# A change to a kernel

A Trainium2 kernel in raw Bass. Each change is traced through the code before it is run; then its result is given, and at the end why.

## The inputs

From the reference program:

~~~python
kernel_name = 'mk_xattn_ffn_d1_seqx_r4_b34ea5'
~~~

The reference program's inputs, by name, type and shape:

~~~text
x: float32 [8, 256, 256]
ctx_1024: float32 [8, 77, 256]
L0_xattn_ln_gamma: float32 [256]
L0_xattn_ln_beta: float32 [256]
L0_xattn_w_q: float32 [256, 1024]
L0_xattn_w_kv: float32 [256, 2048]
L0_xattn_w_out: float32 [1024, 256]
L0_xattn_b_out: float32 [256]
L0_xattn_gate: float32 [1]
L0_ffn_w_gate: int32 [768, 256]
L0_ffn_w_up: int32 [768, 256]
L0_ffn_w_down: int32 [256, 768]
~~~

## The kernel

This version passes the check below. Parts that the changes do not touch are left out, as marked.

~~~python
from contextlib import ExitStack
import concourse.bass as bass
from concourse import mybir
F32 = mybir.dt.float32
F32R = mybir.dt.float32r
I32 = mybir.dt.int32
ACT = mybir.ActivationFunctionType
ALU = mybir.AluOpType
AXIS_X = mybir.AxisListType.X
P = 128
BANK = 512
HEADS = 16
EPS = 1e-5
RSQRT_SEED = 0x5F3759DF
HOISTED = 2
PE_ORDER = "S2 S3 T0 T1 X1T XT V0 G0 G1 T2 G2 G3 T3 G4 V1 G5 S0 S1 O0 O1 D0 D1".split()
DVE_ORDER = "M2 M3 LN1 Z2 LN X1 Z3 O0 H0 H1 H2 H3 H4 O1 H5 M0 Z0 R0 M1 R1 AG Y0 Y1 Z1".split()
ACT_ORDER = "Ta E2 C0 C1 X1 E3 X O0 t0 t1 h0 C2 t2 h1 t3 C3 h2 h3 t4 O1 Tb t5 h4 E0 h5 E1".split()
POOL_ORDER = "P2 B X P3 h0 h1 Ta h2 h3 h4 h5 Tb P0 LN P1".split()
SP_ORDER = "RES LN V OUT".split()
PE_START = "v0 v2 v1 XT v3 v4 v5 FL S0 v6 S1 v7 v8 v9".split()
ACT_START = "Ta X v3 v2 v1 v5 v4 Tb v6 E0 E1 WO".split()
DVE_START = "F0 LN v0 F2 B0 F1 B2 B1 BC BR M0 M1 Z0 v7 v8 v9 Z1".split()
POOL_START = "XS Ta X Tb P0 P1 WO".split()
ACT_TS = "1 3 4 6 7".split()
WARM_UP = (8, 12, 18, 6)
STATS_PER_JOB = 2
EXACT = 4096.0
QUANT = 1.0 / 127.0
def xattn_ffn_kernel(nc, x, ctx_in, ln_gamma, ln_beta, w_q, w_kv, w_out, b_out, gate,
                     w_gate, w_up, w_down, out):
    B, S, D = x.shape
    K = ctx_in.shape[1]
    INNER = w_q.shape[1]
    DH = INNER // HEADS
    HID = w_gate.shape[0]
    DC = D // P
    NT = S // P
    IC = INNER // P
    FC = HID // P
    HK = HEADS * K
    HG = HEADS // 2
    HB = HG // 2
    CR = B * K
    RC = (CR + P - 1) // P
    HALF = B // 2
    HC = HALF * K
    SCALE = DH ** -0.5
    NU = 2 * NT
    GK = HG * K
    BK = HB * K
    Q = NT * P
    WP = 4
    VS = 4
    LN_STEPS = 3 + 12
    X_STEPS = 4 + 12
    assert HB * K <= BANK and DC == 2 and NT == 2 and 2 * DH == P and RC == VS + 1 and K <= P
    x_dram = x.rearrange("b (t p) d -> p b t d", p=P)
    out_dram = out.rearrange("b (t p) d -> p b t d", p=P)
    ctx_rows = ctx_in.rearrange("b k d -> (b k) d")
    v_scratch = nc.dram_tensor("v_scratch", (CR, INNER), F32, kind="Internal").ap()
    whole, weights_in, parts_in, before_loop = ExitStack(), ExitStack(), ExitStack(), ExitStack()
    with whole:
        def sem(name):
            return whole.enter_context(nc.semaphore(name))
        def sb(name, shape, dt=F32, where=whole):
            return where.enter_context(nc.sbuf_tensor(name, shape, dt))
        wo_hi = sb("wo_hi", [P, IC, D], F32R)
        wo_lo = sb("wo_lo", [P, IC, D], F32R)
        wv_hi = wo_hi[:].rearrange("p i d -> p (i d)").rearrange("p (c n) -> p c n", c=DC)
        wv_lo = wo_lo[:].rearrange("p i d -> p (i d)").rearrange("p (c n) -> p c n", c=DC)
# ... lines 72 to 82 left out
        inexact = sb("inexact", [1, 1], I32)
        x_ln = sb("x_ln", [P, NT, D])
        x_hat = sb("x_hat", [P, NT, D])
        with weights_in:
            wv_raw = sb("wv_raw", [P, DC, INNER], where=weights_in)
            wqt_hi = sb("wqt_hi", [P, IC, D], F32R, where=weights_in)
            stats1 = sb("stats1", [P, 2, 6], where=weights_in)
# ... lines 90 to 96 left out
        with parts_in:
            ctx_raw = sb("ctx_raw", [P, RC, D], where=parts_in)
            wk_raw = sb("wk_raw", [P, DC, INNER], where=parts_in)
            wk_hi = sb("wk_hi", [P, DC, INNER], F32R, where=parts_in)
            wk_lo = sb("wk_lo", [P, DC, INNER], F32R, where=parts_in)
            wq_raw = sb("wq_raw", [P, DC, INNER], where=parts_in)
        t_all = sb("t_all", [P, DC, B, HK])
        with before_loop:
            wqt_lo = sb("wqt_lo", [P, IC, D], F32R, where=before_loop)
            kt_hi = sb("kt_hi", [P, IC, CR], F32R, where=before_loop)
            kt_lo = sb("kt_lo", [P, IC, CR], F32R, where=before_loop)
            sb("gap", [P, 160 + 2 * IC * D], where=before_loop)
            wg_raw = sb("wg_raw", [P, FC, D], where=before_loop)
            wu_raw = sb("wu_raw", [P, FC, D], where=before_loop)
            wd_raw = sb("wd_raw", [P, DC, HID], where=before_loop)
            ct_hi = sb("ct_hi", [P, DC, CR], F32R, where=before_loop)
# ... lines 113 to 120 left out
        total = sb("total", [P, NU, HG])
        v = sb("v", [K, INNER])
        with ExitStack() as after_t:
            v_out = sb("v_out", [P, VS, INNER], where=after_t)
            wo_raw = sb("wo_raw", [P, IC, D], where=after_t)
        pt = sb("pt", [K, HG, Q])
        o_hi = sb("o_hi", [P, IC, Q], F32R)
        o_lo = sb("o_lo", [P, IC, Q], F32R)
        with ExitStack() as raw_read:
            wu_t = sb("wu_t", [P, DC, HID], where=raw_read)
# ... lines 131 to 136 left out
        with ExitStack() as v_made:
            sb("slot", [P, NT, D], where=v_made)
            wg_t = sb("wg_t", [P, DC, HID], where=v_made)
        stream = sb("stream", [P, 2, NT, D])
        tanh_g = sb("tanh_g", [P, 2, Q])
        hid = sb("hid", [P, 2, Q])
        stats = sb("stats", [P, NT, 6])
        mv = sb("mv", [P, NT, 2])
        var_eps = sb("var_eps", [P, NT])
        half_var = sb("half_var", [P, NT])
        rstd = sb("rstd", [P, NT])
        tmp = sb("tmp", [P, NT])
        spare = sb("spare", [P, 1])
        spare_pool = sb("spare_pool", [P, NT])
        ps = whole.enter_context(nc.psum_tensor("ps", [P, 8, BANK], F32))
        ps_s = ps[:, 0:4, :].rearrange("p (u r) n -> p u r n", u=2)
        ps_p = ps[:, 4:6, :]
        ps_m = ps[:, 6:8, :]
        s_in = {n: sem(f"in_{n}") for n in "ctx wq wv wo wg wu wd small".split()}
        s_wk = [sem(f"in_wk_{i}") for i in range(WP)]
        s_xs = [sem(f"x_for_stats_{i}") for i in range(2)]
        s_vfirst, s_vrest = sem("v_first_rows_stored"), sem("v_other_rows_stored")
        s_ident0, s_ident = sem("ident_zeroed"), sem("ident_ready")
        s_job = sem("job_done")
        s_act, s_dve = sem("job_copied_by_act"), sem("job_copied_by_dve")
        s_wkh, s_wkl = sem("wk_hi_ready"), sem("wk_lo_ready")
        s_wvh, s_wvl = sem("wv_hi_ready"), sem("wv_lo_ready")
        s_woh, s_wol = sem("wo_hi_ready"), sem("wo_lo_ready")
        s_float = [sem(f"{n}_made_float") for n in ("wg", "wu", "wd")]
        s_large = [sem(f"largest_of_{n}") for n in ("wg", "wu", "wd")]
        s_row, s_rows = sem("largest_of_a_partition"), sem("largest_of_partitions_transposed")
        s_flag = sem("inexact_flag_step")
        s_wf = [sem(f"{n}_in_place") for n in ("wg", "wu", "wd")]
        s_tgate, s_bias = sem("tanh_gate_ready"), sem("bias_ready")
        s_stat, s_aggr, s_ln = sem("x_stats_done"), sem("x_aggr_done"), sem("x_norm_step")
        xln_in, xres_in, v_in, y_out = sem("xln_in"), sem("xres_in"), sem("v_in"), sem("y_out")
        scores_done, pt_done, pv_done = sem("scores_done"), sem("pt_done"), sem("pv_done")
        xt_done, x2t_done, gu_done = sem("xt_done"), sem("x2t_done"), sem("gu_done")
# ... lines 175 to 188 left out
        def last_user(b, name):
            at = shared.index(name) - 2
            while at >= 0:
                n, k = shared[at], int(shared[at][1]) if shared[at][1].isdigit() else 0
                if n == "XT" and not (isinstance(b, int) and b >= B - 1):
                    return xn_done, DC * (b + 2)
# ... lines 195 to 198 left out
                if not (isinstance(b, int) and b == 0):
# ... lines 200 to 203 left out
                    if n[0] == "D":
                        return y_done, NT * (b - 1) + k + 1
                at -= 2
            return None
        def wait(eng, s, value):
            if isinstance(value, int) and value <= 0:
                return
            eng.wait_ge(s, value)
        jobs = [("ctx", r) for r in range(RC)]
        for step in "k0 k1 k2 w0 w1 k3 k4 w2 w3 k5 k6 k7".split():
            jobs += [("k" if step[0] == "k" else "wq", int(step[1:]))]
        jobs += [("t", i, n, c) for i in range(IC) for n in range(2) for c in range(DC)]
        first_t, last_t = jobs.index(("t", 0, 0, 0)), len(jobs) - 1
        first_v = len(jobs)
        jobs += [("v", r, n) for r in range(RC) for n in range(2)]
        last_v = len(jobs) - 1
        first_f = len(jobs)
        stand_in = {n: first_f + i for i, n in enumerate(m for m in PE_ORDER if m == "X1T" or m[0] in "GD")}
        copied_at = {"X1" if n == "X1T" else ("H" if n[0] == "G" else "Y") + n[1]: m for n, m in stand_in.items()}
        jobs += [(w, f) for w in ("wg", "wu", "wd") for f in range(FC // 2)]
        other = 6 + 1 - bank["XT"]
        def banks_of(n):
            j = jobs[n]
            if j[0] == "ctx":
                return [j[1]]
            if j[0] == "k":
                at = 2 * ((j[1] + 1) % 3)
                return [at, at + 1]
            if j[0] == "wq":
                return [6 + j[1] % 2]
            if j[0] == "t":
                at = 2 * ((n - first_t) % 4)
                return [at, at + 1]
            if j[0] == "v":
                return [(4, 5, other)[(n - first_v) % 3]]
            return [6 + bank[{m: n for n, m in stand_in.items()}[n]]]
        def job_of(token):
            if token[0] == "v":
                return first_v + int(token[1:])
        act_t = {first_t + i for i in range(4 * IC) if str(i % 8) in ACT_TS}
        both = [n for n in range(first_t)]
        act_jobs = both + sorted(act_t) + [job_of(s) for s in ACT_START if job_of(s) is not None]
        dve_jobs = both + [n for n in range(first_t, first_v) if n not in act_t]
        dve_jobs += [job_of(s) for s in DVE_START if job_of(s) is not None]
        dve_jobs += [copied_at[s] for s in DVE_ORDER if s in copied_at]
        by_act = {n: i + 1 for i, n in enumerate(act_jobs)}
        by_dve = {n: i + 1 for i, n in enumerate(dve_jobs)}
        holder, before = {}, []
        for n in range(len(jobs)):
            before.append(sorted({holder[k] for k in banks_of(n) if k in holder}))
            holder.update({k: n for k in banks_of(n)})
        def evacuated(eng, n):
            if n in by_act:
                eng.wait_ge(s_act, by_act[n])
            if n in by_dve:
                eng.wait_ge(s_dve, by_dve[n])
        turn_parity = [0]
        def residual_of(b, ago=0):
            return stream[:, (turn_parity[0] + ago) % 2]
        def last(b):
            return isinstance(b, int) and b == B
        def gate_up_psum(b, f):
            return ps[:, f, :] if last(b) else ps_m[:, bank[f"G{f}"], :]
        def rows(r):
            return min(P, CR - r * P)
        def psum_of(n):
            j, b = jobs[n], banks_of(n)[0]
            if j[0] == "ctx":
                return ps[:, b, 0:DC * P].rearrange("p (c r) -> p c r", c=DC)[:, :, 0:rows(j[1])]
            if j[0] == "v":
                return ps[0:rows(j[1]), b, :]
            if j[0] == "k":
                return ps[:, b:b + 2, 0:HC]
            if j[0] == "t":
                return ps[:, b:b + 2, 0:HC].rearrange("p e (b k) -> p e b k", k=K)
            return ps[:, b, :].rearrange("p (c r) -> p c r", c=2)
        def target(n):
            j = jobs[n]
            if j[0] == "v":
                return v_out[0:rows(j[1]), j[1] % VS, j[2] * BANK:(j[2] + 1) * BANK]
            if j[0] == "wg":
                return wg_t[:, :, j[1] * 2 * P:(j[1] + 1) * 2 * P]
            if j[0] == "wu":
                return wu_t[:, :, j[1] * 2 * P:(j[1] + 1) * 2 * P]
            if j[0] == "wd":
                return wd_t[:, 2 * j[1]:2 * j[1] + 2, :]
            return t_all[:, j[3], j[2] * HALF:(j[2] + 1) * HALF,
                         2 * j[1] * K:2 * (j[1] + 1) * K].rearrange("p b (e k) -> p e b k", e=2)
        def parts(n):
            j = jobs[n]
            if j[0] == "ctx":
                cols = slice(j[1] * P, j[1] * P + rows(j[1]))
                return [(psum_of(n), ct_hi[:, :, cols], ct_lo[:, :, cols])]
            if j[0] == "k":
                return [(psum_of(n), kt_hi[:, j[1], :].rearrange("p (n c) -> p n c", n=2),
                         kt_lo[:, j[1], :].rearrange("p (n c) -> p n c", n=2))]
            pairs = slice(2 * j[1], 2 * j[1] + 2)
            return [(psum_of(n), wqt_hi[:, pairs, :], wqt_lo[:, pairs, :])]
        def rsqrt(step, carry, r, v, half, tmp):
            tt = nc.gpsimd.tensor_tensor
            n = v.shape[1]
            step(tt(half, v, consts[:, 1, 0:n], ALU.mult))
            carry()
            step(nc.gpsimd.tensor_scalar(r.bitcast(I32), v.bitcast(I32), -0.5, RSQRT_SEED, ALU.mult, ALU.add))
            for _ in range(3):
                step(tt(tmp, r, r, ALU.mult))
                step(tt(tmp, tmp, half, ALU.mult))
                step(tt(tmp, tmp, consts[:, 2, 0:n], ALU.add))
                step(tt(r, tmp, r, ALU.mult))
        def start(order, stages):
            for name in order:
                part, fn, *args = stages.get(name, (None, None))
                if part == "start":
                    fn(*args)
                elif part == "next":
                    fn(0, *args)
                else:
                    stages["job"](job_of(name))
        def batches(eng, order, stages):
            def body(b, now=True, ffn=True, nxt=True, parity=1):
                turn_parity[0] = b % 2 if isinstance(b, int) else parity
                for name in order:
                    part, fn, *args = stages[name]
                    if part == "now" and now:
                        fn(b, *args)
                    if part == "ffn" and ffn:
                        fn(b, *args)
                    if part == "ffn" and not ffn and "fill" in stages:
                        stages["fill"](name)
                    if part == "next" and nxt:
                        fn(b + 1, *args)
# ... lines 335 to 338 left out
            body(B - 1, nxt=False)
            body(B, now=False, nxt=False)
        block = whole.enter_context(nc.Block())
        @block.sync
        def _(sp):
            def weights_in_place(i):
                for f in range(FC // 2):
                    evacuated(sp, first_f + i * FC // 2 + f)
                sp.dma_start((wg, wu, wd)[i][:].bitcast(F32), (wg_t, wu_t, wd_t)[i][:]).then_inc(s_wf[i], 16)
            def load_res(b):
                if isinstance(b, int) and b == 0:
                    sp.wait_ge(s_job, last_v + 1)
                if isinstance(b, int) and b == 1:
                    sp.wait_ge(s_wf[0], 16)
                if not (isinstance(b, int) and b < 2):
                    sp.wait_ge(y_out, 16 * (b - 1))
                sp.dma_start(residual_of(b), x_dram[:, b]).then_inc(xres_in, 16)
            def load_ln(n):
                wait(sp, xhat_done, NT * n)
                sp.dma_start(x_ln[:], x_dram[:, n]).then_inc(xln_in, 16)
            def store(b):
                sp.wait_ge(y_done, NT * b)
                sp.dma_start(out_dram[:, b - 1], residual_of(b, 1)).then_inc(y_out, 16)
            def load_v(n):
                if isinstance(n, int) and n == 1:
                    weights_in_place(0)
                    weights_in_place(1)
                    sp.wait_ge(s_vrest, 16 * (RC - 1))
                wait(sp, pv_done, NU * n)
                sp.dma_start(v[:], v_scratch.rearrange("(b k) n -> b k n", k=K)[n]).then_inc(v_in, 16)
                if isinstance(n, int) and n == 1:
                    weights_in_place(2)
            sp.dma_start(ctx_raw[:, 0:RC - 1, :],
                         ctx_rows[0:(RC - 1) * P, :].rearrange("(r p) d -> p r d", p=P)).then_inc(s_in["ctx"], 16)
            sp.dma_start(ctx_raw[0:rows(RC - 1), RC - 1, :], ctx_rows[(RC - 1) * P:CR, :]).then_inc(s_in["ctx"], 16)
            w_kv_rows = w_kv.rearrange("(c p) n -> p c n", p=P)
            for i in range(WP):
                cols = slice(i * INNER // WP, (i + 1) * INNER // WP)
                sp.dma_start(wk_raw[:, :, cols], w_kv_rows[:, :, cols]).then_inc(s_wk[i], 16)
                if i == 0:
                    sp.dma_start(wq_raw[:], w_q.rearrange("(c p) n -> p c n", p=P)).then_inc(s_in["wq"], 16)
            sp.dma_start(wv_raw[:], w_kv_rows[:, :, INNER:2 * INNER]).then_inc(s_in["wv"], 16)
            for name, raw, w in (("wg", wg_raw, w_gate), ("wu", wu_raw, w_up), ("wd", wd_raw, w_down)):
                sp.dma_start(raw[:].bitcast(I32), w.rearrange("(r p) n -> p r n", p=P)).then_inc(s_in[name], 16)
            for b in range(B - 1, -1, -1):
                if b < B - 2:
                    sp.wait_ge(s_stat, NT * (B - 2 - b))
                sp.dma_start((x_hat if b % 2 else x_ln)[:], x_dram[:, b]).then_inc(xln_in if b == 0 else s_xs[b % 2], 16)
            sp.wait_ge(s_job, last_t + 1)
            sp.dma_start(wo_raw[:], w_out.rearrange("(i p) n -> p i n", p=P)).then_inc(s_in["wo"], 16)
            for r in range(RC):
                for n in range(2):
                    evacuated(sp, first_v + 2 * r + n)
                sp.dma_start(v_scratch[r * P:r * P + rows(r), :],
                             v_out[0:rows(r), r % VS, :]).then_inc(s_vfirst if r == 0 else s_vrest, 16)
                if r == 1:
                    sp.wait_ge(s_vfirst, 16)
                    load_v(0)
            batches(sp, SP_ORDER, {"RES": ("now", load_res), "LN": ("next", load_ln),
                                   "OUT": ("ffn", store), "V": ("next", load_v)})
            sp.wait_ge(y_out, 16 * B)
        @block.tensor
        def _(pe):
            mm = nc.tensor.matmul
            def job(n):
                j = jobs[n]
                kind = j[0]
                for m in before[n]:
# ... lines 407 to 415 left out
                if kind == "k":
                    i = j[1]
                    if i == 0:
                        evacuated(pe, RC - 1)
                    if i % (IC // WP) == 0:
                        pe.wait_ge(s_wkl, i // (IC // WP) + 1)
                    ws = slice(i * P, (i + 1) * P)
                    for n2 in range(2):
                        cols = slice(n2 * HC, (n2 + 1) * HC)
                        for c in range(DC):
                            mm(o[:, n2, :], wk_hi[:, c, ws], ct_hi[:, c, cols], start=c == 0, stop=False)
                            mm(o[:, n2, :], wk_hi[:, c, ws], ct_lo[:, c, cols], start=False, stop=False)
                            ins = mm(o[:, n2, :], wk_lo[:, c, ws], ct_hi[:, c, cols], start=False, stop=c == DC - 1)
                if kind == "wq":
                    if j[1] == 0:
                        pe.wait_ge(s_in["wq"], 16)
                    for a in range(2):
                        i = 2 * j[1] + a
                        for c in range(DC):
                            ins = nc.tensor.transpose(o[:, a, c * P:(c + 1) * P],
                                                      wq_raw[:, c, i * P:(i + 1) * P], ident[:])
                if kind == "t":
                    i, half, c = j[1:]
                    if half == 0 and c == 0:
                        evacuated(pe, jobs.index(("k", i)))
                        evacuated(pe, jobs.index(("wq", i // 2)))
                    cols = slice(half * HC, (half + 1) * HC)
                    ws = slice(c * P, (c + 1) * P)
# ... lines 444 to 458 left out
                if kind in ("wg", "wu", "wd"):
# ... lines 460 to 464 left out
                    for a in range(2):
                        for c in range(2):
# ... lines 467 to 470 left out
                            else:
                                raw = wg_raw if kind == "wg" else wu_raw
                                ins = nc.tensor.transpose(o[:, c, a * P:(a + 1) * P],
                                                          raw[:, 2 * j[1] + a, c * P:(c + 1) * P], ident[:])
                ins.then_inc(s_job, 1)
            def warm_up(at, times):
                for _ in range(times):
                    mm(ps[:, at, 0:P], ident[:], ident[:], start=True, stop=True)
            def transpose_largest():
                pe.wait_ge(s_row, 1)
                evacuated(pe, last_t - 2)
                nc.tensor.transpose(ps[0:1, 3, 0:P], largest_row[:], ident[:]).then_inc(s_rows, 1)
            pe.wait_ge(s_ident, 1)
            warm_up(7, WARM_UP[0])
            pe.wait_ge(s_in["ctx"], 32)
            for n in range(first_v):
                job(n)
                if n == RC - 1:
                    warm_up(7, WARM_UP[1])
            def claim(b, name):
                if isinstance(b, int) and b < 0:
                    return
                user = last_user(b, name)
                if user:
                    pe.wait_ge(*user)
# ... lines 496 to 531 left out
            def values(b, g):
                pe.wait_ge(pt_copied, 8 * b + 4 * g + 4)
                if g == 0:
                    pe.wait_ge(v_in, 16 * (b + 1))
                for i in range(2):
                    for pair in range(2):
                        for e in range(2):
                            h = 4 * i + 2 * pair + e
                            gh = g * HG + h
                            ins = mm(ps_p[e * DH:(e + 1) * DH, i, pair * Q:(pair + 1) * Q],
                                     v[:, gh * DH:(gh + 1) * DH], pt[:, h, :], start=True, stop=True)
                    ins.then_inc(pv_done, 1)
            def transpose_x(n):
                pe.wait_ge(xhat_done, NT * (n + 1))
                if isinstance(n, int) and n == 0:
                    evacuated(pe, last_t)
                claim(n - 1, "XT")
                for c in range(DC):
                    for t in range(NT):
                        ins = nc.tensor.transpose(ps_m[:, bank["XT"], c * Q + t * P:c * Q + (t + 1) * P],
                                                  x_hat[:, t, c * P:(c + 1) * P], ident[:])
                ins.then_inc(xt_done, 1)
            def transpose_x1(b):
                if last(b):
                    warm_up(0, WARM_UP[2])
                pe.wait_ge(x1hat_done, NT * b)
                for c in range(DC):
                    for t in range(NT):
                        ins = nc.tensor.transpose(ps_m[:, bank["X1T"], c * Q + t * P:c * Q + (t + 1) * P],
                                                  x1_hat[:, t, c * P:(c + 1) * P], ident[:])
                ins.then_inc(x2t_done, 1)
                if last(b):
                    warm_up(0, WARM_UP[3])
            def whole(ap, general):
                return ap.bitcast(F32) if general else ap
# ... lines 567 to 582 left out
            def last_down(general):
                for f in range(FC):
                    pe.wait_ge(hlo_done, FC * (B - 1) + f + 1)
                    for t in range(NT):
                        o = ps_m[:, bank[f"D{t}"], 0:D]
                        ts = slice(t * P, (t + 1) * P)
                        mm(o, whole(h_hi[:, f, ts], general), whole(wd[:, f, :], general), start=f == 0, stop=False)
                        ins = mm(o, whole(h_lo[:, f, ts], general), whole(wd[:, f, :], general), start=False, stop=f == FC - 1)
                        if f == FC - 1:
                            ins.then_inc(down_done, 1)
# ... lines 593 to 609 left out
            def project(b, t):
# ... lines 611 to 617 left out
                ts = slice(t * P, (t + 1) * P)
                for i in range(IC):
                    mm(o, o_hi[:, i, ts], wo_hi[:, i, :], start=i == 0, stop=False)
                    mm(o, o_hi[:, i, ts], wo_lo[:, i, :], start=False, stop=False)
                    ins = mm(o, o_lo[:, i, ts], wo_hi[:, i, :], start=False, stop=i == IC - 1)
                ins.then_inc(proj_done, 1)
            def stages_of(general):
                stages = {"X1T": ("ffn", transpose_x1), "XT": ("next", transpose_x)}
                for u in range(NU):
                    stages[f"S{u}"] = ("next" if u < HOISTED else "now", scores, u)
                    stages[f"T{u}"] = ("now", transpose_probs, u // NT, u % NT)
                for t in range(NT):
# ... lines 630 to 645 left out
        def _(act):
            act.dma_start(gamma[:], ln_gamma.rearrange("(c p) -> p c", p=P),
                          allow_slow_non_contiguous=True).then_inc(s_in["small"], 16)
            act.dma_start(beta[:], ln_beta.rearrange("(c p) -> p c", p=P),
                          allow_slow_non_contiguous=True).then_inc(s_in["small"], 16)
            act.dma_start(tgate[:], gate.rearrange("(a n) -> a n", a=1).to_broadcast([P, 1])).then_inc(s_in["small"], 16)
            act.dma_start(bias[:], b_out.rearrange("(a n) -> a n", a=1).to_broadcast([P, D])).then_inc(s_in["small"], 16)
            def copy(n):
                act.wait_ge(s_job, n + 1)
                if n < first_t:
                    for part in parts(n):
                        ins = nc.scalar.copy(part[1], part[0])
                    ins.then_inc(s_act, 1)
                else:
                    if jobs[n][0] == "v" and jobs[n][1] == VS:
                        act.wait_ge(s_vfirst, 16)
                    nc.scalar.copy(target(n), psum_of(n)).then_inc(s_act, 1)
            def wk_part(i):
                cols = slice(i * INNER // WP, (i + 1) * INNER // WP)
                act.wait_ge(s_wk[i], 16)
                nc.scalar.copy(wk_hi[:, :, cols], wk_raw[:, :, cols]).then_inc(s_wkh, 1)
            def wout_hi():
                act.wait_ge(s_in["wo"], 16)
                act.wait_ge(s_job, last_v + 1)
                nc.scalar.copy(wo_hi[:], wo_raw[:]).then_inc(s_woh, 1)
            for n in act_jobs:
                if n < first_v:
                    copy(n)
                if jobs[n] == ("ctx", RC - 1):
                    for i in range(WP // 2):
                        wk_part(i)
                if jobs[n][0] == "k" and jobs[n][1] < WP // 2:
                    wk_part(jobs[n][1] + WP // 2)
                if n == first_t - 1:
                    act.wait_ge(s_in["small"], 64)
                    nc.scalar.activation(tgate[:], tgate[:], ACT.Tanh).then_inc(s_tgate, 1)
            def exponentials(b, u):
                act.wait_ge(sub_done, NU * b + u + 1)
                nc.scalar.activation(probs[:, u, :], probs[:, u, :], ACT.Exp, scale=SCALE).then_inc(exp_done, 1)
            def copy_pt(b, g, t):
                for q in range(2):
                    m = 4 * g + 2 * t + q
                    act.wait_ge(pt_done, 8 * b + m + 1)
                    if t == 0 and q == 0:
                        wait(act, pv_done, NU * b + 2 * g)
                        if isinstance(b, int) and b == 0 and g == 0:
                            act.wait_ge(s_vrest, 16 * (RC - 1))
                    nc.scalar.copy(pt[:, q * HB:(q + 1) * HB, t * P:(t + 1) * P],
                                   ps_p[0:K, m % 2, :].rearrange("k (h q) -> k h q", h=HB)).then_inc(pt_copied, 1)
            def copy_o(b, g):
                for i in range(2):
                    n = 2 * g + i
                    act.wait_ge(pv_done, NU * b + n + 1)
                    if n == 0:
                        wait(act, proj_done, NT * b)
                    nc.scalar.copy(o_hi[:, 2 * n:2 * n + 2, :],
                                   ps_p[:, i, :].rearrange("p (i q) -> p i q", i=2)).then_inc(ohi_done, 1)
            def split_t(n, g):
                if isinstance(n, int) and n == 0:
                    act.wait_ge(s_job, last_t + 1)
                    act.wait_ge(s_dve, max(by_dve[m] for m in by_dve if m <= last_t))
                    act.wait_ge(s_act, max(by_act[m] for m in by_act if m <= last_t))
                if not (isinstance(n, int) and n == 0):
                    act.wait_ge(scores_done, NU * (n - 1) + NT * (g + 1))
                    act.wait_ge(tlo_done, 2 * (n - 1) + g + 1)
                nc.scalar.copy(t_hi[:, :, g * GK:(g + 1) * GK],
                               t_all[:, :, n, g * GK:(g + 1) * GK]).then_inc(thi_done, 1)
            def affine_x(n):
                act.wait_ge(xt_done, n + 1)
                if not (isinstance(n, int) and n == 0):
                    act.wait_ge(xnhi_done, n)
                    act.wait_ge(xnlo_done, n)
                for c in range(DC):
                    nc.scalar.activation(xn[:, c, :], ps_m[:, bank["XT"], c * Q:(c + 1) * Q], ACT.Identity,
                                         scale=gamma[:, c:c + 1], bias=beta[:, c:c + 1]).then_inc(xn_done, 1)
                act.wait_ge(xn_done, DC * (n + 1))
                if not (isinstance(n, int) and n == 0):
                    act.wait_ge(scores_done, NU * n)
                nc.scalar.copy(xn_hi[:], xn[:]).then_inc(xnhi_done, 1)
            def split_x2(b):
                act.wait_ge(x2t_done, b)
                nc.scalar.copy(x2_hi[:], ps_m[:, bank["X1T"], :].rearrange("p (c q) -> p c q", c=DC)).then_inc(x2hi_done, 1)
            def tanh(b, f):
                act.wait_ge(gu_done, FC * (b - 1) + f + 1)
                if f >= 2:
                    act.wait_ge(gated, FC * (b - 1) + f - 1)
                nc.scalar.activation(tanh_g[:, f % 2, :], gate_up_psum(b, f)[:, 0:Q], ACT.Tanh,
                                     scale=QUANT / 2).then_inc(tanh_done, 1)
            def split_h(b, f):
                act.wait_ge(hid_done, FC * (b - 1) + f + 1)
                nc.scalar.copy(h_hi[:, f, :], hid[:, f % 2, :]).then_inc(hhi_done, 1)
# ... lines 737 to 750 left out
        def _(pool):
# ... lines 752 to 757 left out
            for i in range(WP):
                cols = slice(i * INNER // WP, (i + 1) * INNER // WP)
                pool.wait_ge(s_wkh, i + 1)
                nc.gpsimd.tensor_tensor(wk_lo[:, :, cols], wk_raw[:, :, cols], wk_hi[:, :, cols].bitcast(F32),
                                        ALU.subtract).then_inc(s_wkl, 1)
            pool.wait_ge(s_in["wv"], 16)
            nc.gpsimd.tensor_copy(wv_hi, wv_raw[:]).then_inc(s_wvh, 1)
            pool.wait_ge(s_wvh, 1)
            nc.gpsimd.tensor_tensor(wv_lo, wv_raw[:], wv_hi.bitcast(F32), ALU.subtract).then_inc(s_wvl, 1)
            steps = [0]
            def step(ins):
                steps[0] += 1
                ins.then_inc(s_ln, 1)
                if steps[0] < X_STEPS:
                    pool.wait_ge(s_ln, steps[0])
            def nothing():
                pass
            def x_scales():
                pool.wait_ge(consts_set, 3)
                pool.wait_ge(s_aggr, B * NT)
                tt = nc.gpsimd.tensor_tensor
                step(nc.gpsimd.tensor_copy(mean1[:], mv1[:, :, 0]))
                step(nc.gpsimd.tensor_scalar(var1[:], mv1[:, :, 1], 1.0 + EPS, EPS * EPS, ALU.mult, ALU.add))
                rsqrt(step, nothing, rstd1[:], var1[:], half1[:], tmp1[:])
                assert steps[0] == X_STEPS
            def wout_lo():
                pool.wait_ge(s_woh, 1)
                nc.gpsimd.tensor_tensor(wo_lo[:], wo_raw[:], wo_hi[:].bitcast(F32), ALU.subtract).then_inc(s_wol, 1)
            def normalise(b, u):
                pool.wait_ge(rec_done, NU * b + u + 1)
                p = probs[:, u, :].rearrange("p (h k) -> p h k", k=K)
                nc.gpsimd.tensor_tensor(p, p, total[:, u, :].unsqueeze(2).to_broadcast([P, HG, K]),
                                        ALU.mult).then_inc(probs_done, 1)
            def split_t(n, g):
                pool.wait_ge(thi_done, 2 * n + g + 1)
                cols = slice(g * GK, (g + 1) * GK)
                nc.gpsimd.tensor_tensor(t_lo[:, :, cols], t_all[:, :, n, cols], t_hi[:, :, cols].bitcast(F32),
                                        ALU.subtract).then_inc(tlo_done, 1)
            def split_xn(n):
                pool.wait_ge(xnhi_done, n + 1)
                nc.gpsimd.tensor_tensor(xn_lo[:], xn[:], xn_hi[:].bitcast(F32), ALU.subtract).then_inc(xnlo_done, 1)
            def split_h(b, f):
                pool.wait_ge(hhi_done, FC * (b - 1) + f + 1)
                nc.gpsimd.tensor_tensor(h_lo[:, f, :], hid[:, f % 2, :], h_hi[:, f, :].bitcast(F32),
                                        ALU.subtract).then_inc(hlo_done, 1)
# ... lines 803 to 807 left out
                def step(ins):
                    done[0] += 1
                    ins.then_inc(ln_step, 1)
                    if done[0] < LN_STEPS:
                        pool.wait_ge(ln_step, LN_STEPS * b + done[0])
                def carry():
                    nc.gpsimd.tensor_tensor(spare_pool[:], consts[:, 0, 0:NT], consts[:, 1, 0:NT], ALU.mult)
# ... lines 815 to 817 left out
            def bias_x(b):
                if isinstance(b, int) and b == 0:
                    pool.wait_ge(s_bias, 1)
                pool.wait_ge(xres_in, 16 * (b + 1))
                nc.gpsimd.tensor_tensor(residual_of(b), residual_of(b), bias[:].unsqueeze(1).to_broadcast([P, NT, D]),
                                        ALU.add).then_inc(xres_biased, 1)
            stages = {"Ta": ("next", split_t, 0), "Tb": ("next", split_t, 1), "B": ("now", bias_x),
                      "X": ("next", split_xn), "LN": ("now", norm_scale)}
            for u in range(NU):
                stages[f"P{u}"] = ("next" if u < HOISTED else "now", normalise, u)
            for f in range(FC):
                stages[f"h{f}"] = ("ffn", split_h, f)
# ... lines 830 to 833 left out
        def _(dve):
            def copy(n):
                dve.wait_ge(s_job, n + 1)
                if n < first_t:
                    dve.wait_ge(s_act, by_act[n])
                    for psum, hi, lo in parts(n):
                        ins = nc.vector.tensor_tensor(lo, psum, hi.bitcast(F32), ALU.subtract)
                    ins.then_inc(s_dve, 1)
                else:
                    if jobs[n][0] == "v" and jobs[n][1] == VS:
                        dve.wait_ge(s_vfirst, 16)
                    nc.vector.tensor_copy(target(n), psum_of(n)).then_inc(s_dve, 1)
            def stat(i):
                b, t = B - 1 - i // NT, i % NT
                if b == 0:
                    dve.wait_ge(xln_in, 16)
                else:
                    dve.wait_ge(s_xs[b % 2], 16 * ((B - b - 1) // 2 + 1))
                if i >= 2:
                    dve.wait_ge(s_aggr, i - 1)
                nc.vector.bn_stats(stats1[:, i % 2, :], (x_hat if b % 2 else x_ln)[:, t, :]).then_inc(s_stat, 1)
                dve.wait_ge(s_stat, i + 1)
                nc.vector.bn_aggr(mv1[:, NT * b + t, :], stats1[:, i % 2, :]).then_inc(s_aggr, 1)
            def to_float(i):
                name, raw = (("wg", wg_raw), ("wu", wu_raw), ("wd", wd_raw))[i]
                dve.wait_ge(s_in[name], 16)
                nc.vector.tensor_copy(raw[:], raw[:].bitcast(I32)).then_inc(s_float[i], 1)
            def largest_weight(i):
                dve.wait_ge(s_float[i], 1)
                raw = (wg_raw, wu_raw, wd_raw)[i]
                nc.vector.tensor_reduce(largest[:, i:i + 1], raw[:].rearrange("p a b -> p (a b)"), AXIS_X, ALU.max,
                                        apply_absolute_value=True).then_inc(s_large[i], 1)
            def largest_of_partition():
                for s in s_large:
                    dve.wait_ge(s, 1)
                nc.vector.reduce_max(largest_row[:], largest[:], AXIS_X).then_inc(s_row, 1)
            def exactness():
                dve.wait_ge(s_rows, 1)
                nc.vector.reduce_max(largest_of_all[:], ps[0:1, 3, 0:P], AXIS_X).then_inc(s_flag, 1)
                dve.wait_ge(s_flag, 1)
                nc.vector.tensor_scalar(inexact[:], largest_of_all[:], EXACT, None, ALU.is_gt).then_inc(s_flag, 1)
            stats_at = 0
            for n in dve_jobs:
                if n < first_v:
                    copy(n)
                if first_t <= n < first_v:
                    for _ in range(STATS_PER_JOB):
                        if stats_at < B * NT:
                            stat(stats_at)
                            stats_at += 1
                if n == first_t - 1:
                    dve.wait_ge(s_tgate, 1)
                    nc.vector.tensor_scalar(bias[:], bias[:], tgate[:, 0:1], None, ALU.mult).then_inc(s_bias, 1)
            def maxima(b, u):
                dve.wait_ge(scores_done, NU * b + u + 1)
                s = ps_s[:, u % 2, :, 0:BK].rearrange("p r (h k) -> p r h k", k=K)
                if not (isinstance(b, int) and b == 0):
                    dve.wait_ge(sub_done, NU * (b - 1) + u + 1)
                nc.vector.reduce_max(top[:, u, :].rearrange("p (r h) -> p r h", r=2), s, AXIS_X).then_inc(max_done, 1)
                dve.wait_ge(max_done, NU * b + u + 1)
                if not (isinstance(b, int) and b == 0):
                    dve.wait_ge(pt_done, 8 * (b - 1) + 2 * (u + 1))
# ... lines 896 to 899 left out
            def sums(b, u):
                dve.wait_ge(exp_done, NU * b + u + 1)
                if not (isinstance(b, int) and b == 0):
                    dve.wait_ge(probs_done, NU * (b - 1) + u + 1)
                nc.vector.reduce_sum(total[:, u, :], probs[:, u, :].rearrange("p (h k) -> p h k", k=K),
                                     AXIS_X).then_inc(sum_done, 1)
                dve.wait_ge(sum_done, NU * b + u + 1)
                nc.vector.reciprocal(total[:, u, :], total[:, u, :]).then_inc(rec_done, 1)
            def split_o(b, g):
                for i in range(2):
                    n = 2 * g + i
                    dve.wait_ge(ohi_done, NU * b + n + 1)
                    if n == 0:
                        wait(dve, proj_done, NT * b)
                        if isinstance(b, int) and b == 0:
                            dve.wait_ge(s_wol, 1)
                    nc.vector.tensor_tensor(o_lo[:, 2 * n:2 * n + 2, :],
                                            ps_p[:, i, :].rearrange("p (i q) -> p i q", i=2),
                                            o_hi[:, 2 * n:2 * n + 2, :].bitcast(F32), ALU.subtract).then_inc(olo_done, 1)
            def split_x2(b):
                dve.wait_ge(x2hi_done, b)
                nc.vector.tensor_tensor(x2_lo[:], ps_m[:, bank["X1T"], :].rearrange("p (c q) -> p c q", c=DC),
                                        x2_hi[:].bitcast(F32), ALU.subtract).then_inc(x2lo_done, 1)
            def hidden(b, f):
                n = FC * (b - 1) + f
                dve.wait_ge(tanh_done, n + 1)
                if f >= 2:
                    dve.wait_ge(hlo_done, n - 1)
                nc.vector.scalar_tensor_tensor(hid[:, f % 2, :], tanh_g[:, f % 2, :], 1.0,
                                               gate_up_psum(b, f)[:, 0:Q], ALU.add, ALU.mult).then_inc(gated, 1)
                dve.wait_ge(gated, n + 1)
                nc.vector.tensor_tensor(hid[:, f % 2, :], hid[:, f % 2, :], gate_up_psum(b, f)[:, Q:2 * Q],
                                        ALU.mult).then_inc(hid_done, 1)
            def normalise_x(n):
                if isinstance(n, int) and n == 0:
                    dve.wait_ge(s_ln, X_STEPS)
                dve.wait_ge(xln_in, 16 * (n + 1))
                if not (isinstance(n, int) and n == 0):
                    dve.wait_ge(xt_done, n)
                for t in range(NT):
                    col = NT * n + t
                    at = slice(col, col + 1) if isinstance(n, int) else bass.ds(col, 1)
                    nc.vector.tensor_scalar(x_hat[:, t, :], x_ln[:, t, :], mean1[:, at], rstd1[:, at],
                                            ALU.subtract, ALU.mult).then_inc(xhat_done, 1)
            def result(b, t):
                dve.wait_ge(down_done, NT * (b - 1) + t + 1)
                x1 = residual_of(b, 1)[:, t, :]
                nc.vector.scalar_tensor_tensor(x1, ps_m[:, bank[f"D{t}"], 0:D], 0.5 * QUANT ** 3, x1, ALU.mult, ALU.add).then_inc(y_done, 1)
            def residual(b, t):
                dve.wait_ge(proj_done, NT * b + t + 1)
                if t == 0:
                    dve.wait_ge(xres_biased, b + 1)
                x1 = residual_of(b)[:, t, :]
                nc.vector.scalar_tensor_tensor(x1, ps_m[:, bank[f"O{t}"], 0:D], tgate[:, 0:1], x1,
                                               ALU.mult, ALU.add).then_inc(x1_done, 1)
                dve.wait_ge(x1_done, NT * b + t + 1)
                nc.vector.bn_stats(stats[:, t, :], x1).then_inc(stat_done, 1)
            def aggregate(b):
                dve.wait_ge(stat_done, NT * (b + 1))
                nc.vector.memset(spare[:], 0.0).then_inc(spare_cleared, 1)
                for t in range(NT):
                    nc.vector.bn_aggr(mv[:, t, :], stats[:, t, :]).then_inc(aggr_done, 1)
                if isinstance(b, int) and b == B - 1:
                    last_norm_scale()
# ... lines 964 to 966 left out
                def step(ins, signals=1):
                    done[0] += signals
                    ins.then_inc(ln_step, signals)
                    if done[0] < LN_STEPS * B:
                        dve.wait_ge(ln_step, done[0])
# ... lines 972 to 979 left out
            def normalise_x1(b):
                dve.wait_ge(ln_step, LN_STEPS * (b + 1))
                for t in range(NT):
                    nc.vector.tensor_scalar(x1_hat[:, t, :], residual_of(b, 1)[:, t, :], mv[:, t, 0:1], rstd[:, t:t + 1],
                                            ALU.subtract, ALU.mult).then_inc(x1hat_done, 1)
# ... lines 985 to 1004 left out
_INS = ["x", "ctx_1024", "L0_xattn_ln_gamma", "L0_xattn_ln_beta", "L0_xattn_w_q", "L0_xattn_w_kv",
        "L0_xattn_w_out", "L0_xattn_b_out", "L0_xattn_gate", "L0_ffn_w_gate", "L0_ffn_w_up", "L0_ffn_w_down"]
def kernel(**inputs):
# ... lines 1008 to 1012 left out
    for name in _INS:
        a = np.ascontiguousarray(inputs[name])
        arrays[f"in_{name}"] = a
        args.append(nc.dram_tensor(f"in_{name}", a.shape, mybir.dt.from_np(a.dtype), kind="ExternalInput").ap())
    shape = arrays["in_x"].shape
    args.append(nc.dram_tensor("out", shape, F32, kind="ExternalOutput").ap())
# ... lines 1019 to 1022 left out
~~~

## The check

Each version is built for the chip and then run in the instruction-level simulator with its race detector on. The run must end, and the outputs must be finite and agree with the reference within bounds. A version can fail by a data race, a semaphore race, a deadlock, NaN or inf, wrong values, a read of memory that it has not written, or a refusal by the build. The simulator fills memory that was never written with NaN and refuses most reads of bytes that still belong to an earlier tile.

## Change 1, to the kernel above

~~~diff
--- before.py
+++ after.py
@@ -22,9 +22,9 @@
 ACT_START = "Ta X v3 v2 v1 v5 v4 Tb v6 E0 E1 WO".split()
 DVE_START = "F0 LN v0 F2 B0 F1 B2 B1 BC BR M0 M1 Z0 v7 v8 v9 Z1".split()
 POOL_START = "XS Ta X Tb P0 P1 WO".split()
-ACT_TS = "1 3 4 6 7".split()
+ACT_TS = "1 3 5 6 8 10 12 13 15".split()
+STATS_AFTER = "k2 w1 k3 k4 k5 k6 t0 t1".split()
 WARM_UP = (8, 12, 18, 6)
-STATS_PER_JOB = 2
 EXACT = 4096.0
 QUANT = 1.0 / 127.0
 def xattn_ffn_kernel(nc, x, ctx_in, ln_gamma, ln_beta, w_q, w_kv, w_out, b_out, gate,
@@ -154,7 +154,7 @@
         ps_m = ps[:, 6:8, :]
         s_in = {n: sem(f"in_{n}") for n in "ctx wq wv wo wg wu wd small".split()}
         s_wk = [sem(f"in_wk_{i}") for i in range(WP)]
-        s_xs = [sem(f"x_for_stats_{i}") for i in range(2)]
+        s_xs = [sem(f"x_for_stats_{i}") for i in range(4)]
         s_vfirst, s_vrest = sem("v_first_rows_stored"), sem("v_other_rows_stored")
         s_ident0, s_ident = sem("ident_zeroed"), sem("ident_ready")
         s_job = sem("job_done")
@@ -240,7 +240,7 @@
         def job_of(token):
             if token[0] == "v":
                 return first_v + int(token[1:])
-        act_t = {first_t + i for i in range(4 * IC) if str(i % 8) in ACT_TS}
+        act_t = {first_t + i for i in range(4 * IC) if str(i % 16) in ACT_TS}
         both = [n for n in range(first_t)]
         act_jobs = both + sorted(act_t) + [job_of(s) for s in ACT_START if job_of(s) is not None]
         dve_jobs = both + [n for n in range(first_t, first_v) if n not in act_t]
@@ -260,6 +260,7 @@
         turn_parity = [0]
         def residual_of(b, ago=0):
             return stream[:, (turn_parity[0] + ago) % 2]
+        x_room = [x_hat[:], stream[:, 0], stream[:, 1], x_ln[:]]
         def last(b):
             return isinstance(b, int) and b == B
         def gate_up_psum(b, f):
@@ -348,6 +349,7 @@
             def load_res(b):
                 if isinstance(b, int) and b == 0:
                     sp.wait_ge(s_job, last_v + 1)
+                    sp.wait_ge(s_stat, NT * B)
                 if isinstance(b, int) and b == 1:
                     sp.wait_ge(s_wf[0], 16)
                 if not (isinstance(b, int) and b < 2):
@@ -375,15 +377,16 @@
             for i in range(WP):
                 cols = slice(i * INNER // WP, (i + 1) * INNER // WP)
                 sp.dma_start(wk_raw[:, :, cols], w_kv_rows[:, :, cols]).then_inc(s_wk[i], 16)
-                if i == 0:
-                    sp.dma_start(wq_raw[:], w_q.rearrange("(c p) n -> p c n", p=P)).then_inc(s_in["wq"], 16)
-            sp.dma_start(wv_raw[:], w_kv_rows[:, :, INNER:2 * INNER]).then_inc(s_in["wv"], 16)
+            sp.dma_start(wq_raw[:], w_q.rearrange("(c p) n -> p c n", p=P)).then_inc(s_in["wq"], 16)
+            for i in range(B):
+                b, at = B - 1 - i, i % 4
+                if i >= 4:
+                    sp.wait_ge(s_stat, NT * (i - 3))
+                sp.dma_start(x_room[at], x_dram[:, b]).then_inc(xln_in if b == 0 else s_xs[at], 16)
+                if i == 3:
+                    sp.dma_start(wv_raw[:], w_kv_rows[:, :, INNER:2 * INNER]).then_inc(s_in["wv"], 16)
             for name, raw, w in (("wg", wg_raw, w_gate), ("wu", wu_raw, w_up), ("wd", wd_raw, w_down)):
                 sp.dma_start(raw[:].bitcast(I32), w.rearrange("(r p) n -> p r n", p=P)).then_inc(s_in[name], 16)
-            for b in range(B - 1, -1, -1):
-                if b < B - 2:
-                    sp.wait_ge(s_stat, NT * (B - 2 - b))
-                sp.dma_start((x_hat if b % 2 else x_ln)[:], x_dram[:, b]).then_inc(xln_in if b == 0 else s_xs[b % 2], 16)
             sp.wait_ge(s_job, last_t + 1)
             sp.dma_start(wo_raw[:], w_out.rearrange("(i p) n -> p i n", p=P)).then_inc(s_in["wo"], 16)
             for r in range(RC):
@@ -668,11 +671,12 @@
                 act.wait_ge(s_in["wo"], 16)
                 act.wait_ge(s_job, last_v + 1)
                 nc.scalar.copy(wo_hi[:], wo_raw[:]).then_inc(s_woh, 1)
+            wk_part(0)
             for n in act_jobs:
                 if n < first_v:
                     copy(n)
                 if jobs[n] == ("ctx", RC - 1):
-                    for i in range(WP // 2):
+                    for i in range(1, WP // 2):
                         wk_part(i)
                 if jobs[n][0] == "k" and jobs[n][1] < WP // 2:
                     wk_part(jobs[n][1] + WP // 2)
@@ -844,14 +848,15 @@
                         dve.wait_ge(s_vfirst, 16)
                     nc.vector.tensor_copy(target(n), psum_of(n)).then_inc(s_dve, 1)
             def stat(i):
-                b, t = B - 1 - i // NT, i % NT
+                n, t = i // NT, i % NT
+                b, at = B - 1 - n, n % 4
                 if b == 0:
                     dve.wait_ge(xln_in, 16)
                 else:
-                    dve.wait_ge(s_xs[b % 2], 16 * ((B - b - 1) // 2 + 1))
+                    dve.wait_ge(s_xs[at], 16 * (n // 4 + 1))
                 if i >= 2:
                     dve.wait_ge(s_aggr, i - 1)
-                nc.vector.bn_stats(stats1[:, i % 2, :], (x_hat if b % 2 else x_ln)[:, t, :]).then_inc(s_stat, 1)
+                nc.vector.bn_stats(stats1[:, i % 2, :], x_room[at][:, t, :]).then_inc(s_stat, 1)
                 dve.wait_ge(s_stat, i + 1)
                 nc.vector.bn_aggr(mv1[:, NT * b + t, :], stats1[:, i % 2, :]).then_inc(s_aggr, 1)
             def to_float(i):
@@ -872,15 +877,17 @@
                 nc.vector.reduce_max(largest_of_all[:], ps[0:1, 3, 0:P], AXIS_X).then_inc(s_flag, 1)
                 dve.wait_ge(s_flag, 1)
                 nc.vector.tensor_scalar(inexact[:], largest_of_all[:], EXACT, None, ALU.is_gt).then_inc(s_flag, 1)
-            stats_at = 0
+            def stats_after(name):
+                if name in STATS_AFTER:
+                    for t in range(NT):
+                        stat(NT * STATS_AFTER.index(name) + t)
             for n in dve_jobs:
                 if n < first_v:
                     copy(n)
-                if first_t <= n < first_v:
-                    for _ in range(STATS_PER_JOB):
-                        if stats_at < B * NT:
-                            stat(stats_at)
-                            stats_at += 1
+                if n < first_t:
+                    stats_after(jobs[n][0][0] + str(jobs[n][1]))
+                elif n < first_v:
+                    stats_after(f"t{dve_jobs.index(n) - first_t}")
                 if n == first_t - 1:
                     dve.wait_ge(s_tgate, 1)
                     nc.vector.tensor_scalar(bias[:], bias[:], tgate[:, 0:1], None, ALU.mult).then_inc(s_bias, 1)
~~~

### Trace

1. The diff in order.
- `ACT_TS` changes to nine residues, and `act_t` uses `i % 16`. This splits the t copies between ACT and DVE (`s_act`, `s_dve`, `by_act`, `by_dve`).
- `STATS_AFTER` replaces `STATS_PER_JOB`.
- `s_xs` grows from 2 to 4 semaphores.
- `x_room = [x_hat, stream[:,0], stream[:,1], x_ln]` is new.
- `load_res(0)` also waits `s_stat >= NT*B`.
- On SP, `wq_raw` loads after all `wk` parts. The x loads move ahead of the weights and cycle through four rooms, with `wv_raw` loaded after i=3.
- On ACT, `wk_part(0)` runs before the first ctx copy.
- `stat(i)` uses room `n % 4`. Stats follow jobs k2, w1, k3, k4, k5, k6, t0, t1.

2. Shapes. NT=2 and DC=2, so S=256 and D=256. The orders name G0..G5, so FC=6 and HID=768. HEADS=16 and 2*DH=128 give INNER=1024 and IC=8. Eight stats names fit B=8. RC=5 and HB*K<=512 then put K in 65..80.

3. The t split. For i in 0..31, ACT takes residues 1,3,5,6,8,10,12,13,15, and DVE takes the rest. Both lists are sorted, and `by_act` and `by_dve` are rebuilt from them. PE waits through `before` and `evacuated`, which use those maps; `split_t` takes the maxima. `transpose_largest` waits for job `last_t - 2` (i=29, residue 13, now ACT), banks 2*(29%4)=2 and 3, and reads through the same map. The printed waits follow the new split.

4. x semaphores. Trip n=0 is b=7 in room 0 on `s_xs[0]`, reaching 16. n=4 is b=3 in room 0, reaching 32, and `stat` waits 16*(4//4+1)=32. n=7 is b=0 in room 3 on `xln_in`, wait 16. Load i=4 waits `s_stat >= 2`, i=5 waits 4 and i=7 waits 8, so the former occupant of each room has been read before its reload, and no two loads of one semaphore are in flight. The counts hold.

5. Can this stall? DVE after k2 waits for load 0, which waits for nothing. After w1, k3 and k4 it needs loads 1, 2 and 3, also unconditional. After k5 it needs load 4, which needs stats 0 and 1, already done. After t1 it needs load 7, which needs 8 stats. The indices `dve_jobs.index(n) - first_t` are 0 and 1 for the first two DVE t jobs, because `both` has `first_t` entries. All 16 stats are issued and no cycle shows. `wk_part(0)` needs only `s_wk[0]`, so it does not depend on the ctx copy behind it.

6. Are the rooms free that early? `x_hat` and `x_ln` have their own space from the beginning. `stream` does not: `slot` and `wg_t` are allocated in `v_made`, released, and `stream` takes their place. `stream[:,0]` is `slot`, 512 floats. The stack below it was released from `before_loop`, so the question is what of `before_loop` lies under `slot`.

7. Layout of `before_loop` in floats per partition from its base, with K=77 tried (CR=616):
- `wqt_lo` 0..2048
- `kt_hi` to 6976
- `kt_lo` to 11904
- `gap` (160+4096) to 16160
- `wg_raw` to 17696, `wu_raw` to 19232, `wd_raw` to 20768
- `ct_hi` (2*616=1232) to 22000, and its `ct_lo` partner further on

8. Layout after the release. Printed after it are `total` 32, `v` 1024 and then 6144 for `pt`, `o_hi`, `o_lo` (the same length as `v_out` plus `wo_raw`). Declarations between lines 113-120 and 131-136 are left out, so an exact address cannot be proved. Still, the used but undeclared buffers have known sizes: `t_hi`, `t_lo`, `probs` at 2464 each, `xn`, `xn_hi`, `xn_lo` at 512 each, and `top` 32 make 8960. Adding 7200 gives 16160, exactly the end of `gap`. Next, `x1_hat`, `x2_hi`, `x2_lo` (512 each) and `h_hi`, `h_lo` (1536 each) make 4608, exactly the three raw weights, as the stack name `raw_read` suggests. That puts `slot` at 20768, the start of `ct_hi`.

9. Do printed waits agree with that placement? `load_res(0)`, the former first writer of `stream[:,0]`, waits `sp.wait_ge(s_job, last_v + 1)`, the end of the v jobs; the stack is named `v_made`. A v job multiplies the context, held in `ct_hi` and `ct_lo`, by `wv`. The guard is what an overlay on `ct_hi` requires. The code of `load_res` names `s_wf[0]` for an int `b` of 1, which fits `wg_t` under `stream[:,1]`. Both sources point to `stream` covering 20768..21792, inside `ct_hi`.

10. What now orders the new x writes? In the SP block, loads i=1 (b=6, `stream[:,0]`) and i=2 (b=5, `stream[:,1]`) follow the `wq_raw` issue with no wait; only i>=4 waits. ACT writes `ct_hi[:, :, cols]` after the ctx jobs. PE reads `ct_hi[:, c, cols]` in all k jobs, and the v jobs need the context after `last_t`. Nothing from ACT or PE orders the SP DMAs against these. Loads i=5 and i=6 wait `s_stat` only, and land around k6 and the t jobs, before the v jobs.

11. Could queue placement rescue it? The Trainium skill's DMA page says DMAs are ordered only by completion semaphores, not by queue position. Even a late landing would precede the v jobs' context reads, since the stats after w1 and k3 consume these rooms. The added `s_stat` wait in `load_res(0)` protects the stats from the residual load, not `ct_hi` from the stats loads.

12. Other places. `wv_raw` after i=3 is still guarded by `s_in["wv"]`, and `wq_raw` by its own semaphore. `stats1` keeps its alternating `s_aggr` guard.

13. Forecast. The unguarded x loads into `stream[:,0]` and `stream[:,1]` are expected to overlap live `ct_hi`. A race is met first, from the DMA write against ACT's write or PE's read; overwritten context and wrong values would follow. The remaining doubt is the unprinted declarations.

Verdict before the run: it fails with a data race (chance of passing: 8 in 100).

### Result

The version failed with a data race.

~~~text
RaceCondition: Single-core race (core 0)
WRITE(ct_hi) without proper synchronization with prior op WRITE(stream) that updates x_for_stats_1 to 16, but this WRITE only waited on x_for_stats_1 >= 0. The prior op is SDMA packets on HWDGE queue of SP (qSPDynamicHW) engines 0,1,2,3,4,5,6,7,8,9,10,11,12,13,14,15 (#8 on engine 0).
Prior Instruction I-60 :  SP DMACopy out=[dt.float32@stream_set:[[1024, 128], [256, 2], [1, 256]]] in=[dt.float32@in_x_set+393216:[[256, 128], [32768, 2], [1, 256]]] queue=qSPDynamicHW mode=Copy oob_is_err=True cce_op=AluOpType.bypass single_packet=False ant_dge_precooked=True  update:S[x_for_stats_1]+=16
Current Instruction I-3231 : ACT TensorCopy wait:S[job_done]>=1 out=[dt.float32r@ct_hi_set:[[1232, 128], [616, 2], [1, 128]]] in=[dt.float32@ps_set:[[4096, 128], [1, 256]]]  update:S[job_copied_by_act]++1
~~~

## Trying a fix

Steps 6 to 10 found this fault. ACT's first context copy into `ct_hi` (row length 1232, so `CR` is 616 and `K` 77) waits only `job_done>=1`; the unguarded SP load into `stream[:, 0]`, counted by `x_for_stats_1`, shares its bytes. Rooms 1 and 2 need bytes that are idle until the stats finish.

~~~diff
--- before.py
+++ after.py
@@ -261,5 +261,5 @@
         def residual_of(b, ago=0):
             return stream[:, (turn_parity[0] + ago) % 2]
-        x_room = [x_hat[:], stream[:, 0], stream[:, 1], x_ln[:]]
+        x_room = [x_hat[:], wo_raw[:, 0:NT, :], wo_raw[:, NT:2 * NT, :], x_ln[:]]
         def last(b):
             return isinstance(b, int) and b == B
~~~

By step 8's total, `wo_raw` likely covers floats 14112 to 16160, inside the unused `gap` (11904 to 16160), so early loads there meet nothing live. Its weight load waits `s_job` for `last_t`; that job, t index 31, needs banks 6 and 7 from index 27, which DVE copies after all stats. Four rooms and all counts stay. The remaining risk is the unprinted declarations and a fault hidden behind this race; a pass is likely. Chance of passing: 84 in 100.

The patched version passed the check.

The run confirms that moving rooms 1 and 2 to `wo_raw` removes the race; the patched version was not run on a chip. It cures the fault and keeps the four rooms and early loads. Placing `wo_raw` inside `gap`, and PE's wait behind t index 27, rest on left-out lines. The added `sp.wait_ge(s_stat, NT * B)` in `load_res` no longer guards a room in `stream` and by the printed code could go.

## Why change 1 failed

The rule that decides the case is that a DMA's write is known to have landed only once its completion semaphore has its full count, as the Trainium skill's page "DMA: Bandwidth & Descriptors" says. An access that must follow the write is safe behind that count, and a DMA that must follow another engine's access has to be issued behind a wait that covers that access. Before the change, early x used `x_hat` and `x_ln`, and `stream` was first written after `sp.wait_ge(s_job, last_v + 1)`. A chip would be harmed too: x either overwrites `ct_hi`, or `ct_hi` destroys x before its stats.

The trace in hindsight. Steps 6 to 10 decided it: the overlay sum and the unguarded loads i=1 and i=2. The sums recount correctly: 16160, 20768, 4608. One timing is too narrow. Step 10 says loads i=5 and i=6 "land around k6 and the t jobs"; their waits are `s_stat >= 4` and `>= 6`, met by the stats after w1 and k3, so they may land from there on. Its sentence "Nothing from ACT or PE orders the SP DMAs against these" is too broad: it holds between loads i=1 and i=2 and ACT's writes, but the `s_stat` counts that i=5 and i=6 wait for come after DVE's context copies, which waited on `s_act` for ACT's writes of `ct_hi`. The overlay rested on left-out declarations, with sizes inferred from use; the message settles that `stream` and `ct_hi` overlap and fixes CR at 616. Step 10's claim that the v jobs read the context rests on left-out lines of `job`, and neither run shows it. The patched version's pass agrees with the inferred place of `wo_raw` but does not prove the addresses.

To carry over. When an early load is moved into a buffer allocated on a released stack region, add up which earlier buffer holds those bytes and check that some wait orders the new write after the last use of that earlier buffer, as the wait before the old first write did, or that the loaded data is read before the earlier buffer is first written.
